# A change to a kernel

A Trainium2 kernel in raw Bass. Each change is traced through the code before it is run; then its result is given, and at the end why.

## The inputs

From the reference program:

~~~python
kernel_name = 'mk_vit_tower_d1_tok_img768_r4_afa6cb'
~~~

The reference program's inputs, by name, type and shape:

~~~text
x: float32 [8, 3, 128, 128]
L0_tok_ln_gamma: float32 [3840]
L0_tok_ln_beta: float32 [3840]
L0_tok_w: float32 [3840, 192]
L0_tok_b: float32 [192]
L0_attn_qkv_w: float32 [576, 192]
L0_attn_qkv_b: float32 [576]
L0_attn_out_w: float32 [192, 192]
L0_attn_out_b: float32 [192]
L0_ffn_router_w: float32 [8, 192]
L0_ffn_w1: float32 [8, 192, 768]
L0_ffn_b1: float32 [8, 768]
L0_ffn_w2: float32 [8, 768, 192]
L0_ffn_b2: float32 [8, 192]
~~~

## The kernel

This version passes the check below. Parts that the changes do not touch are left out, as marked.

~~~python
from contextlib import ExitStack
import concourse.bass as bass
from concourse import mybir
F32 = mybir.dt.float32
F32R = mybir.dt.float32r
U32 = mybir.dt.uint32
ALU = mybir.AluOpType
ACT = mybir.ActivationFunctionType
AX_X = mybir.AxisListType.X
P = 128
PATCH = 16
LN_EPS = 1e-5
HEADS = 12
STRIDE = 8
NEG = -1e30
def vit_tower(nc, x, tok_gamma, tok_beta, tok_w, tok_b, qkv_w, qkv_b, out_w, out_b,
              router_w, w1, b1, w2, b2, out):
    B, C, IMG, _ = x.shape
    D = tok_w.shape[1]
    E, _, F = w1.shape
    GRID = IMG // PATCH
    S = GRID * GRID
    T = B * S
    TT = T // P
    HD = D // HEADS
    NK = S // STRIDE
    SHIFTS = 5
    FEAT = SHIFTS * C * PATCH * PATCH
    QR = PATCH // 2
    REM = D - P
    FC = F // P
    SPAN = 3 * D + D + E
    OUT0, ROUT0 = 3 * D, 4 * D
    WROWS = 96
    HALO = 112
    NX = 8
    LMH = 2 * D + 2
    HIGH0 = D + 2
    STAGE = 2 * F + FC * D
    assert (D, HD, S, T, E, F) == (192, 16, 64, 512, 8, 768)
    with ExitStack() as ctx:
        def sb(name, shape, dt=F32):
            return ctx.enter_context(nc.sbuf_tensor(name, shape, dt))
        def sem(name):
            return ctx.enter_context(nc.semaphore(name))
        ps = ctx.enter_context(nc.psum_tensor("ps", [P, 8, 512], F32))
# ... lines 47 to 124 left out
        qkv = shifted[:, 0:TT * 5 * D].rearrange("p (t n) -> p t n", t=TT)
        kv = qkv[:, :, D:].rearrange("p t (s n) -> p t s n", s=2)
        vbd = shifted[:, TT * 5 * D:TT * 5 * D + B * D].rearrange("p (b n) -> p b n", b=B)
        G, TG = 2, 2 * P
        prod = halo[:, 0:4 * D].rearrange("p (r s n) -> p r s n", r=2, s=2)
# ... lines 130 to 135 left out
        NS = NK + 2
# ... lines 137 to 148 left out
        NG = 4
# ... lines 150 to 154 left out
        oh = sb("oh", [P, 2, TT, E])
        gs = sb("gs", [P, 4, TT])
        gates = sb("gates", [P, TT, E])
        gt = halo[0:E, 0:T].rearrange("e (t p) -> e t p", t=TT)
        lgt = halo[0:E, T:2 * T]
        d_img, d_gb, d_halo_w, d_rows, d_small, d_bqk, d_out = (
            sem(n) for n in ("d_img", "d_gb", "d_halo_w", "d_rows", "d_small", "d_bqk", "d_out"))
        d_wsh = [[sem(f"d_wsh{half}_{s}") for s in range(SHIFTS)] for half in range(2)]
        d_stage = [sem("d_stage0"), sem("d_stage1")]
        d_prev = [sem(f"d_prev{t}") for t in range(TT)]
        c_edge, c_pick, c_halo0, c_gath0, c_pool, c_band, c_shiftm, c_ones, c_mask, c_euler = (
            sem(n) for n in ("c_edge", "c_pick", "c_halo0", "c_gath0", "c_pool", "c_band", "c_shiftm", "c_ones",
                             "c_mask", "c_euler"))
        s_gbps, s_gb, s_m, s_gather = (sem(n) for n in ("s_gbps", "s_gb", "s_m", "s_gather"))
        s_tile = [sem(f"s_tile{c}") for c in range(C)]
        s_xt, s_xhi, s_xlo, s_xsq, s_sqsum = (sem(n) for n in ("s_xt", "s_xhi", "s_xlo", "s_xsq", "s_sqsum"))
        s_ht, s_hcopy, s_hedge, s_hhi, s_hlo, s_hsq = (
            sem(n) for n in ("s_ht", "s_hcopy", "s_hedge", "s_hhi", "s_hlo", "s_hsq"))
        s_merge, s_whi, s_wlo, s_wbeta = (sem(n) for n in ("s_merge", "s_whi", "s_wlo", "s_wbeta"))
        s_wdup, s_watps, s_wathi, s_watlo = (sem(n) for n in ("s_wdup", "s_watps", "s_wathi", "s_watlo"))
        s_beta, s_bias, s_emb, s_sumsq, s_meansq = (sem(n) for n in ("s_beta", "s_bias", "s_emb", "s_sumsq", "s_meansq"))
        s_stat, s_pow, s_u, s_urow = (sem(n) for n in ("s_stat", "s_pow", "s_u", "s_urow"))
        s_t1, s_t2, s_h, s_hb = (sem(n) for n in ("s_t1", "s_t2", "s_h", "s_hb"))
        s_bn, s_mv, s_ve, s_rs, s_n, s_ndup = (sem(n) for n in ("s_bn", "s_mv", "s_ve", "s_rs", "s_n", "s_ndup"))
        s_nt, s_nhi, s_nlo = (sem(n) for n in ("s_nt", "s_nhi", "s_nlo"))
        s_qt, s_qtsb, s_kst, s_ktsb, s_kbd = (sem(n) for n in ("s_qt", "s_qtsb", "s_kst", "s_ktsb", "s_kbd"))
        s_vssb, s_vps, s_vbd = (sem(n) for n in ("s_vssb", "s_vps", "s_vbd"))
        s_first, s_tok, s_vtok, s_qk = (sem(n) for n in ("s_first", "s_tok", "s_vtok", "s_qk"))
        s_prod, s_near, s_sps, s_sc, s_mx, s_sub, s_exp, s_rden = (
            sem(n) for n in ("s_prod", "s_near", "s_sps", "s_sc", "s_mx", "s_sub", "s_exp", "s_rden"))
        s_ptps, s_pt, s_pv, s_nvp, s_nv, s_pvn, s_ao, s_aodup = (
            sem(n) for n in ("s_ptps", "s_pt", "s_pv", "s_nvp", "s_nv", "s_pvn", "s_ao", "s_aodup"))
        s_vbias, s_row, s_at, s_ahi, s_alo, s_op, s_h2 = (
            sem(n) for n in ("s_vbias", "s_row", "s_at", "s_ahi", "s_alo", "s_op", "s_h2"))
        s_n2t, s_n2hi, s_n2lo = (sem(n) for n in ("s_n2t", "s_n2hi", "s_n2lo"))
        s_rl, s_rlsb, s_rt, s_gsub, s_gexp, s_gtop, s_gidx, s_gate = (
            sem(n) for n in ("s_rl", "s_rlsb", "s_rt", "s_gsub", "s_gexp", "s_gtop", "s_gidx", "s_gate"))
        s_gtps, s_gt, s_b2, s_b2add = (sem(n) for n in ("s_gtps", "s_gt", "s_b2", "s_b2add"))
        s_mm1, s_gelu, s_ghi, s_glo, s_mm2 = (sem(n) for n in ("s_mm1", "s_gelu", "s_ghi", "s_glo", "s_mm2"))
        s_w1hi, s_w2hi, s_w1m, s_w1lo, s_w2lo = (
            sem(n) for n in ("s_w1hi", "s_w2hi", "s_w1m", "s_w1lo", "s_w2lo"))
        s_evl, s_acc, s_dve = (sem(n) for n in ("s_evl", "s_acc", "s_dve"))
        block = ctx.enter_context(nc.Block())
        XB = [1, 2, 3, 4, 5, 6]
        HB = [1, 2, 3, 4]
        WB = [5, 6, 5, 6]
        EMB0, SQB, UB, BETAB = 1, 7, 0, 7
        BETA0 = 300
        SQ0 = 256
        NTB, QB, KB, VB, SB = (5, 6), 7, 6, (6, 1, 2, 3), (4, 7)
        PTB, PVB, ATB, OB, N2B = (6, 2), (0, 1), (3, 4), (5, 6), (7, 4)
        RB = 5
        EARLY = 2
        LAG = 3
        HPB = [0, 1, 2, 3]
        GTB = HPB[(2 * FC - LAG - 1) % 4]
        AB = [4, 5, 6, 7]
        WGROUPS = [(0, 0, 4, 0), (1, 0, 4, 0), (0, 4, 4, 384), (1, 4, 4, 384)]
        XGROUPS = 2 * C
        def gather_halo(k):
            px = img.rearrange("p c q (w x) -> p w c q x", x=PATCH)
            q_edge = QR - 1 if k == 0 else 0
            nc.vector.tensor_copy(halo_g[:, k, 1:GRID, 0:3 * QR].rearrange("p w (c q) -> p w c q", c=C),
                                  px[:, 0:GRID - 1, :, :, PATCH - 1]).then_inc(s_gather, 1)
            nc.vector.tensor_copy(halo_g[:, k, 0:GRID - 1, 3 * QR:6 * QR].rearrange("p w (c q) -> p w c q", c=C),
                                  px[:, 1:GRID, :, :, 0]).then_inc(s_gather, 1)
            nc.vector.tensor_copy(halo_g[:, k, :, 64:HALO].rearrange("p w (c x) -> p w c x", c=C),
                                  px[:, :, :, q_edge, :]).then_inc(s_gather, 1)
        GATHERS = 3
        def retile(copy_op, c):
            copy_op(tiles[c], img[:, c].rearrange("p q (w x) -> p w q x", x=PATCH)).then_inc(s_tile[c], 1)
        def split_low(pool, e, slot):
            st, ws = staged[slot], wsplit[slot]
            pool.wait_ge(s_w1hi, e * 2 + 1)
            nc.gpsimd.tensor_tensor(ws[:, W1L:W1L + F], st[:, 0:F], ws[:, W1H:W1H + F].bitcast(F32),
                                    ALU.subtract).then_inc(s_w1m, 1)
            pool.wait_ge(s_w1m, e + 1)
            pool.wait_ge(s_w1hi, e * 2 + 2)
            nc.gpsimd.tensor_tensor(ws[REM:P, W1R:W1R + F], st[REM:P, F:2 * F],
                                    ws[REM:P, W1R:W1R + F].bitcast(F32), ALU.subtract).then_inc(s_w1lo, 1)
            pool.wait_ge(s_w1lo, e + 1)
            pool.wait_ge(s_w2hi, e * 2 + 2)
            w2v = ws[:, W2S:].rearrange("p (c n) -> p c n", c=FC)
            nc.gpsimd.tensor_tensor(w2v[:, :, 0:D], st[:, 2 * F:].rearrange("p (c n) -> p c n", c=FC),
                                    w2v[:, :, D:].bitcast(F32), ALU.subtract).then_inc(s_w2lo, 1)
        def copy(o, a):
            return nc.scalar.activation(o, a, ACT.Copy)
        def split_high(slot, part):
            st, ws = staged[slot], wsplit[slot]
            if part < 2:
                to = (W1H, W1R)[part]
                copy(ws[:, to:to + F], st[:, part * F:(part + 1) * F]).then_inc(s_w1hi, 1)
            else:
                c = slice((part - 2) * FC // 2, (part - 1) * FC // 2)
                copy(ws[:, W2S:].rearrange("p (c n) -> p c n", c=FC)[:, c, D:],
                     st[:, 2 * F:].rearrange("p (c n) -> p c n", c=FC)[:, c]).then_inc(s_w2hi, 1)
        def small_dmas(sp):
            def every(ap):
                return ap.unsqueeze(0).broadcast_to([P, ap.shape[0]])
# ... lines 254 to 267 left out
        SMALL_DMAS, BQK_DMAS = 4, 8
        def triple(dst, x_of, w_of, x_stationary):
            order = ((0, 0), (0, 1), (1, 0), (2, 2), (3, 2)) if x_stationary else \
                ((0, 0), (1, 0), (0, 1), (2, 2), (3, 2))
            for n, (a, b) in enumerate(order):
                lhs, rhs = (x_of(a), w_of(b)) if x_stationary else (w_of(b), x_of(a))
                mm = nc.tensor.matmul(dst, lhs, rhs, start=(n == 0), stop=(n == 4))
            return mm
        HALO_W_DMAS = 3 * C
        def load_expert(sp, e, slot):
            st = staged[slot]
            w1e, w2e = w1[bass.ds(e, 1)], w2[bass.ds(e, 1)]
            sp.dma_start(st[:, 0:F], w1e[:, 0:P, :].rearrange("o p f -> (o p) f")).then_inc(d_stage[slot], 16)
            for half in range(2):
                sp.dma_start(st[half * REM:half * REM + REM, F:2 * F],
                             w1e[:, P:D, :].rearrange("o p f -> (o p) f")).then_inc(d_stage[slot], 16)
            sp.dma_start(st[:, 2 * F:].rearrange("p (c n) -> p c n", c=FC),
                         w2e.rearrange("o (c p) n -> (o p) c n", p=P)).then_inc(d_stage[slot], 16)
        STAGE_DMAS = 4
        @block.sync
        def _(sp):
# ... lines 289 to 292 left out
            OFF = [0, 1, -1, PATCH, -PATCH]
# ... lines 294 to 305 left out
                sp.dma_start(w_halo[QR * (C + c):QR * (C + c + 1)], pv[:, PATCH - 1, 2, c]).then_inc(d_halo_w, 16)
                above_below = bass.AP(tensor=tok_w.tensor, offset=(3 * C + c) * D,
                                      ap=[[SHIFTS * C * D, PATCH], [last_row * D, 2], [1, D]])
                sp.dma_start(w_halo[64 + PATCH * c:64 + PATCH * (c + 1)], above_below).then_inc(d_halo_w, 16)
            small_dmas(sp)
            sp.wait_ge(s_xt, XGROUPS)
            load_expert(sp, 0, 0)
            sp.wait_ge(s_ht, 4)
            load_expert(sp, 1, 1)
            for t in range(TT):
                sp.wait_ge(s_qk, t + 1)
                sp.wait_ge(s_vtok, t + 1)
                if t == 0:
                    sp.wait_ge(s_first, 1)
                sp.dma_start(kv[1:P, t, 1], kv[0:P - 1, t, 0]).then_inc(d_prev[t], 16)
                if t > 0:
                    sp.dma_start(kv[0:1, t, 1], kv[P - 1:P, t - 1, 0]).then_inc(d_prev[t], 16)
            with sp.Fori(1, E // 2) as i:
                for slot in range(2):
                    sp.wait_ge(s_w1lo, i * 2 + slot - 1)
                    sp.wait_ge(s_w2lo, i * 2 + slot - 1)
                    load_expert(sp, i * 2 + slot, slot)
            for t in range(TT):
                sp.wait_ge(s_acc, E * TT + t + 1)
                sp.dma_start(out[t * 2:t * 2 + 2].rearrange("b s d -> (b s) d"),
                             acc[:, t]).then_inc(d_out, 16)
            sp.wait_ge(d_out, 16 * TT)
        @block.gpsimd
        def _(pool):
            nc.gpsimd.memset(gb_nat[:, :, 2, :], 1.0).then_inc(c_ones, 1)
            step = [0]
            def then(ins):
                step[0] += 1
                ins.then_inc(c_pool, 1)
                pool.wait_ge(c_pool, step[0])
            then(nc.gpsimd.memset(band[:], 0.0))
            then(nc.gpsimd.affine_select(out=band[:], in_=band[:], compare_op=ALU.not_equal, fill=1.0,
                                         base=BAND0, pattern=[[-1, 432]], channel_multiplier=1))
            nc.gpsimd.tensor_copy(from_right[:], band[:, BAND0 + 1:BAND0 + 1 + P]).then_inc(c_band, 1)
            then(nc.gpsimd.tensor_copy(from_left[:], band[:, BAND0 - 1:BAND0 - 1 + P]))
            pool.wait_ge(c_band, 1)
            nc.gpsimd.memset(from_right[:, :].rearrange("p (q x) -> p q x", x=PATCH)[:, :, PATCH - 1:PATCH],
                             0.0).then_inc(c_shiftm, 1)
# ... lines 349 to 351 left out
            for pick, base, per in ((pick_left, PICK0 * PATCH, PATCH),
                                    (pick_right, PICK0 * PATCH - (PATCH - 1), PATCH),
                                    (pick_last, PICK0 - (P - PATCH), 1)):
                nc.gpsimd.affine_select(out=pick, in_=pick, compare_op=ALU.not_equal, fill=1.0, base=base,
                                        pattern=[[-per, PICKW]], channel_multiplier=1).then_inc(c_pick, 1)
            pool.wait_ge(c_pick, 3)
            nc.gpsimd.memset(pick_last[:, 0:PICK0], 0.0).then_inc(c_pick, 1)
            nc.gpsimd.memset(halo_g, 0.0).then_inc(c_gath0, 1)
# ... lines 360 to 394 left out
            for c in range(1, C):
                pool.wait_ge(s_xsq, 2 * c + 2)
                for half in range(2):
                    if c > 1:
                        pool.wait_ge(s_sqsum, 2 * (c - 2) + half + 1)
                    nc.gpsimd.tensor_tensor(sq[:, 0, half], sq[:, 0, half], sq[:, c, half],
                                            ALU.add).then_inc(s_sqsum, 1)
            pool.wait_ge(s_hsq, 1)
            nc.gpsimd.tensor_tensor(sq_halo[0:HALO, 0], sq_halo[0:HALO, 0], sq_halo[0:HALO, 1],
                                    ALU.add).then_inc(s_sqsum, 1)
            split_low(pool, 0, 0)
            pool.wait_ge(s_wbeta, 4 * SHIFTS)
            pool.wait_ge(s_merge, 2 * C * SHIFTS)
            nc.gpsimd.memset(kv[0:1, 0, 1], 0.0).then_inc(s_first, 1)
            def rstd(which, g):
                pool.wait_ge(s_ve, which * G + g + 1)
                nc.gpsimd.tensor_tensor(rs[:, which, 2 * g:2 * g + 2], ve[:, which, 2 * g:2 * g + 2],
                                        neg_half[:, 0:2], ALU.pow).then_inc(s_rs, 1)
            pool.wait_ge(c_ones, 3)
            for g in range(G):
                ts = slice(2 * g, 2 * g + 2)
                pool.wait_ge(s_stat, g + 1)
                nc.gpsimd.tensor_tensor(st4[:, 5, ts], st4[:, 4, ts], neg_half[:, ts], ALU.pow).then_inc(s_pow, 1)
                if g == 0:
                    rstd(0, 0)
            rstd(0, 1)
            pool.wait_ge(s_row, 1)
            pool.wait_ge(s_h, TT)
            pool.wait_ge(s_watps, 4)
            nc.gpsimd.tensor_tensor(hb[:], h[:], const_row[:, :].unsqueeze(1).broadcast_to([P, TT, D]),
                                    ALU.add).then_inc(s_hb, 1)
            def near_values(g):
                ts = slice(2 * g, 2 * g + 2)
                pool.wait_ge(s_exp, g + 1)
                for s in range(2):
                    nc.gpsimd.tensor_tensor(part_sum[g][:, s].rearrange("p t (g d) -> p t g d", d=HD),
                                            kv[:, ts, s, D:].rearrange("p t (g d) -> p t g d", d=HD),
                                            pr[:, ts, NK + s].unsqueeze(3).broadcast_to([P, 2, HEADS, HD]),
                                            ALU.mult).then_inc(s_nvp, 1)
                pool.wait_ge(s_nvp, 2 * g + 2)
                nc.gpsimd.tensor_tensor(part_sum[g][:, 0], part_sum[g][:, 0], part_sum[g][:, 1],
                                        ALU.add).then_inc(s_nv, 1)
            pool.wait_ge(s_vtok, TT)
            near_values(0)
            near_values(1)
            rstd(1, 0)
            rstd(1, 1)
            pool.wait_ge(c_euler, 1)
            pool.wait_ge(s_gsub, 1)
            nc.gpsimd.tensor_tensor(gs[:, 1], euler[:], gs[:, 0], ALU.pow).then_inc(s_gexp, 1)
            split_low(pool, 1, 1)
            with pool.Fori(1, E // 2) as i:
                for slot in range(2):
                    split_low(pool, i * 2 + slot, slot)
        @block.scalar
        def _(act):
            gv = tok_gamma.rearrange("(h p k) -> p h k", h=2, k=SHIFTS * C)
            bv = tok_beta.rearrange("(h p k) -> p h k", h=2, k=SHIFTS * C)
            act.dma_start(gb_nat[:, :, 0, :], gv).then_inc(d_gb, 16)
            act.dma_start(gb_nat[:, :, 1, :], bv).then_inc(d_gb, 16)
            act.wait_ge(d_img, 16 * B)
            retile(copy, 1)
            for g in range(XGROUPS):
                c, wh = g // 2, g % 2
                act.wait_ge(s_xt, g + 1)
                src = ps[:, XB[g], :].rearrange("p (w r k) -> p k r w", w=4, k=2)
                for out_t, s_done in ((xh, s_xhi), (sq, s_xsq))[c == C - 1:]:
# ... lines 462 to 465 left out
                    dst = dst.rearrange("p k (r w) -> p k r w", w=GRID)[:, :, :, 4 * wh:4 * wh + 4]
                    nc.scalar.activation(dst, src, ACT.Copy if out_t is xh else ACT.Square).then_inc(s_done, 1)
            for k in range(2):
                for wh in range(2):
                    act.wait_ge(s_ht, 2 * k + wh + 1)
                    src = ps[:, HB[2 * k + wh], :].rearrange("p (w b y h) -> p h b y w", w=4, b=B, h=2)
                    dst = x_halo[:, k].rearrange("p (b y w) -> p b y w", b=B, y=GRID)[:, :, :, 4 * wh:4 * wh + 4]
                    copy(dst[0:64], src[0:64, k]).then_inc(s_hcopy, 1)
                    to, of = ((1, 0), (0, 1))[k]
                    rows = GRID - 1
# ... lines 476 to 481 left out
            copy(wraw[:, 0:8, D:], wraw[:, 0:8, P:D]).then_inc(s_wdup, 1)
            copy(wraw[0:E, 8, D:], wraw[0:E, 8, P:D]).then_inc(s_wdup, 1)
            for half in range(2):
                act.wait_ge(s_merge, C * SHIFTS * (half + 1))
                copy(wlmh[:, half * C:half * C + C, HIGH0:], w_sum[:, half]).then_inc(s_whi, 1)
            act.wait_ge(s_merge, 2 * C * SHIFTS + 2)
            copy(wlmh[0:HALO, 2 * C:NX, HIGH0:], wm_halo[0:HALO]).then_inc(s_whi, 1)
            for n, (rem, _, _, col) in enumerate(WGROUPS):
                act.wait_ge(s_watps, n + 1)
                width = 384 if col == 0 else SPAN - 384
                copy(wat[:, 2 if rem else 0, col:col + width], ps[:, WB[n], 0:width]).then_inc(s_wathi, 1)
                if n == 1:
                    act.wait_ge(d_stage[0], 16 * STAGE_DMAS)
                    split_high(0, 0)
                    split_high(0, 1)
            copy(b1t[:], ps[:, WB[3], 400:400 + E * FC]).then_inc(s_wathi, 1)
            split_high(0, 2)
            split_high(0, 3)
            act.wait_ge(s_emb, 1)
            copy(u_part[:], ps[:, UB, 0:D]).then_inc(s_u, 1)
            act.wait_ge(s_beta, 1)
            copy(bias_row[:], ps[:, BETAB, 0:D]).then_inc(s_bias, 1)
            def high_parts(g, ps_ready, banks, dst, done):
                act.wait_ge(ps_ready, g + 1)
                copy(dst[:, 0:4:2, g * TG:(g + 1) * TG],
                     ps[:, banks[g], :].rearrange("p (k t) -> p k t", k=2)).then_inc(done, 1)
            def transposed_q(g):
                cols = slice(g * TG, (g + 1) * TG)
                act.wait_ge(s_qt, g + 1)
                nc.scalar.activation(qt[:, 0, cols], ps[:, QB, 0:TG], ACT.Identity,
                                     bias=bqk[:, 0:1]).then_inc(s_qtsb, 1)
                nc.scalar.activation(qt[0:REM, 1, cols], ps[0:REM, QB, TG:2 * TG], ACT.Identity,
                                     bias=bqk[0:REM, 1:2]).then_inc(s_qtsb, 1)
            def token_major(t):
                act.wait_ge(s_tok, t + 1)
                copy(kv[:, t, 0, D:], ps[:, 3 * (t % 2) + 2, 0:D]).then_inc(s_vtok, 1)
            def exponentials(g):
                act.wait_ge(s_sub, g + 1)
                nc.scalar.activation(pr[:, 2 * g:2 * g + 2], sc[:, 2 * g:2 * g + 2], ACT.Exp,
                                     scale=float(HD) ** -0.5).then_inc(s_exp, 1)
            def transposed_p(g):
                act.wait_ge(s_ptps, g + 1)
                copy(ptsb[:, g * TG:(g + 1) * TG], ps[0:WROWS, PTB[g], 0:TG]).then_inc(s_pt, 1)
            def last_columns_again(which, g, dst):
                for t in (2 * g, 2 * g + 1):
                    act.wait_ge(s_n, which * TT + t + 1)
                    copy(dst[:, t, D:], dst[:, t, P:D]).then_inc(s_ndup, 1)
            last_columns_again(0, 0, n1)
            high_parts(0, s_nt, NTB, nt, s_nhi)
            last_columns_again(0, 1, n1)
            act.wait_ge(d_bqk, 16 * BQK_DMAS)
            transposed_q(0)
            high_parts(1, s_nt, NTB, nt, s_nhi)
            token_major(0)
            act.wait_ge(s_kst, 1)
            nc.scalar.activation(kts[:, 0], ps[:, KB, 0:S], ACT.Identity, bias=bqk[:, 2:3]).then_inc(s_ktsb, 1)
            nc.scalar.activation(kts[0:REM, 1], ps[0:REM, KB, S:2 * S], ACT.Identity,
                                 bias=bqk[0:REM, 3:4]).then_inc(s_ktsb, 1)
            copy(v_s[:], ps[0:S, KB, 2 * S:2 * S + D]).then_inc(s_vssb, 1)
            token_major(1)
            transposed_q(1)
            token_major(2)
            token_major(3)
            exponentials(0)
            transposed_p(0)
            exponentials(1)
            transposed_p(1)
            for g in range(G):
                act.wait_ge(s_ao, g + 1)
                copy(ao[:, 2 * g:2 * g + 2, D:], ao[:, 2 * g:2 * g + 2, P:D]).then_inc(s_aodup, 1)
                high_parts(g, s_at, ATB, aot, s_ahi)
            for g in range(G):
                last_columns_again(1, g, n2)
                high_parts(g, s_n2t, N2B, n2t, s_n2hi)
            nc.scalar.activation(table_in[:], neg_half[:, 0:1], ACT.Gelu)
            def pair(i, last):
                for j in range(2 * FC):
                    k, f, slot = i * (2 * FC) + j, j % FC, j // FC
                    act.wait_ge(s_mm1, k + 1)
                    nc.scalar.activation(gf[:, j % NG], ps[:, HPB[j % 4], :], ACT.Gelu,
                                         bias=b1t[:, bass.ds(k, 1)]).then_inc(s_gelu, 1)
                    act.wait_ge(s_gelu, k + 1)
                    copy(g_hi[:, j % NG], gf[:, j % NG]).then_inc(s_ghi, 1)
                    if last and slot == 1:
                        continue
                    if f == 1:
                        act.wait_ge(d_stage[1 - slot], (i + 1 + slot) * (16 * STAGE_DMAS))
                    if 1 <= f <= 4:
                        split_high(1 - slot, f - 1)
# ... lines 571 to 574 left out
        def _(pe):
# ... lines 576 to 578 left out
            pe.wait_ge(c_shiftm, 2)
            def shift(n):
                return band[:, BAND0 + n:BAND0 + n + P]
            dst = ps[:, 0, 0:2 * (SHIFTS - 1) * 9].rearrange("p (h s k) -> p s h k", h=2, s=SHIFTS - 1)
# ... lines 583 to 625 left out
            def rows(ch):
                return slice(0, P if ch < 2 * C else HALO)
            def embed(ch, t):
                tok = slice(t * P, (t + 1) * P)
                nc.tensor.matmul(ps[:, EMB0 + t, 0:LMH], xh[rows(ch), ch, tok], wlmh[rows(ch), ch, :],
                                 start=(ch == 0), stop=False)
                return nc.tensor.matmul(ps[:, EMB0 + t, D:LMH], xl[rows(ch), ch, tok], wlmh[rows(ch), ch, D:],
                                        start=False, stop=(ch == NX - 1))
            def weight_sums(ch):
                return nc.tensor.matmul(ps[:, UB, 0:LMH], ones_r[rows(ch), :], wlmh[rows(ch), ch, :],
                                        start=(ch == 0), stop=(ch == NX - 1))
# ... lines 637 to 701 left out
            def transposes(g, src, ready, count, banks, done, again=None):
                for r in range(2):
                    for n in range(2):
                        t = 2 * g + n
                        if r == 0:
                            pe.wait_ge(ready, count(t))
                        elif again:
                            pe.wait_ge(again, count(t))
                        mm = nc.tensor.transpose(ps[:, banks[g], r * TG + n * P:r * TG + (n + 1) * P],
                                                 src[:, t, r * P:(r + 1) * P], ident)
                mm.then_inc(done, 1)
# ... lines 713 to 720 left out
            def nx(cols):
                return lambda a: nt[:, a, cols]
            def wx_(cols):
                return lambda b: wat[:, b, cols]
            def transposed_q(g):
                cols = slice(g * TG, (g + 1) * TG)
                triple(ps[:, QB, 0:TG], nx(cols), wx_(slice(0, P)), False)
                triple(ps[:, QB, TG:2 * TG], nx(cols), wx_(slice(P, 2 * P)), False).then_inc(s_qt, 1)
            def token_major(t):
                b0 = 3 * (t % 2)
                if t >= 2:
                    pe.wait_ge(s_qk, t - 1)
                    pe.wait_ge(s_vtok, t - 1)
                own = slice(t * P, (t + 1) * P)
                triple(ps[:, b0, 0:2 * D], nx(own), wx_(slice(0, 2 * D)), True)
                triple(ps[:, b0 + 2, 0:D], nx(own), wx_(slice(2 * D, 3 * D)), True).then_inc(s_tok, 1)
            transposes(0, n1, s_n, lambda t: t + 1, NTB, s_nt, s_ndup)
            pe.wait_ge(s_stat, 1)
            pe.wait_ge(s_urow, 2)
            pe.wait_ge(s_nhi, 1)
            pe.wait_ge(s_nlo, 1)
            transposed_q(0)
            transposes(1, n1, s_n, lambda t: t + 1, NTB, s_nt, s_ndup)
            pe.wait_ge(s_h, 2)
            pe.wait_ge(s_row, 1)
            token_major(0)
# ... lines 747 to 750 left out
            triple(ps[:, KB, S:2 * S], nx(strided), wx_(slice(D + P, D + 2 * P)), False)
            triple(ps[0:S, KB, 2 * S:2 * S + D], nx(strided), wx_(slice(2 * D, 3 * D)), True).then_inc(s_kst, 1)
            pe.wait_ge(s_h, TT)
            token_major(1)
            pe.wait_ge(s_qtsb, 2)
            transposed_q(1)
            def strided_scores(g):
                pe.wait_ge(s_qtsb, 2 * g + 2)
                pe.wait_ge(s_kbd, 2)
                for b in range(4 * g, 4 * g + 4):
                    tok = slice(b * S, (b + 1) * S)
                    rows = slice(b % 2 * S, (b % 2 + 1) * S)
                    c0 = b // 2 % 2 * HEADS * NK
                    nc.tensor.matmul(ps[rows, SB[g], c0:c0 + 64], qt[:, 0, tok],
                                     kbd_a[:, b].rearrange("p g j -> p (g j)"), start=True, stop=True)
                    mm = nc.tensor.matmul(ps[rows, SB[g], c0 + 64:c0 + 96], qt[0:REM, 1, tok],
                                          kbd_b[0:REM, b].rearrange("p g j -> p (g j)"), start=True, stop=True)
                mm.then_inc(s_sps, 1)
            def repeated_v(n):
                for b in (2 * n, 2 * n + 1):
                    mm = nc.tensor.matmul(ps[0:WROWS, VB[n], (b % 2) * D:(b % 2 + 1) * D],
                                          key_rep[:, b].rearrange("p j g -> p (j g)"), v_s[:], start=True, stop=True)
                mm.then_inc(s_vps, 1)
            strided_scores(0)
            token_major(2)
            pe.wait_ge(s_vssb, 1)
            repeated_v(0)
            token_major(3)
            strided_scores(1)
            repeated_v(1)
            pe.wait_ge(s_vtok, 3)
            repeated_v(2)
            pe.wait_ge(s_qk, TT)
            pe.wait_ge(s_vtok, TT)
            repeated_v(3)
            for g in range(G):
                pe.wait_ge(s_vbd, 2 * g + 2)
                pe.wait_ge(s_exp, g + 1)
                for n in range(2):
                    mm = nc.tensor.transpose(ps[0:WROWS, PTB[g], n * P:(n + 1) * P],
                                             pr[:, 2 * g + n, 0:NK].rearrange("p j g -> p (j g)"), ident)
                mm.then_inc(s_ptps, 1)
                pe.wait_ge(s_pt, g + 1)
# ... lines 794 to 809 left out
            def layer1(i, j):
                ws = wsplit[j // FC]
                c0 = (j % FC) * P
                if j % FC == 0:
                    pe.wait_ge(s_w1m, i * 2 + j // FC + 1)
                    pe.wait_ge(s_w1lo, i * 2 + j // FC + 1)
                triple(ps[:, HPB[j % 4], :], lambda a: n2t[:, a, :],
                       lambda b: ws[:, offs[b] + c0:offs[b] + c0 + P], False).then_inc(s_mm1, 1)
# ... lines 818 to 852 left out
            def gated_biases():
                for t in range(TT):
                    nc.tensor.matmul(ps[:, HPB[t // 2], (t % 2) * D:(t % 2 + 1) * D], gt[:, t], b2sb[:],
                                     start=True, stop=True).then_inc(s_b2, 1)
# ... lines 857 to 878 left out
        def _(dve):
            def tt(o, a, b, op):
                return nc.vector.tensor_tensor(o, a, b, op)
# ... lines 882 to 912 left out
                def part(tensor):
                    return tensor[:, c:2 * C:C, :].rearrange("p k (r w) -> p k r w", w=GRID)[
                        :, :, :, 4 * wh:4 * wh + 4]
# ... lines 916 to 955 left out
            def link(ins):
                n_chain[0] += 1
                ins.then_inc(s_dve, 1)
                dve.wait_ge(s_dve, n_chain[0])
# ... lines 960 to 962 left out
            def small_low_parts(groups):
                for n in groups:
                    rem, _, _, col = WGROUPS[n]
                    width = 384 if col == 0 else SPAN - 384
                    dve.wait_ge(s_wathi, n + 1 + (n == 3))
                    rows = slice(REM, P) if rem else slice(0, P)
                    tt(wat[rows, 2 if rem else 1, col:col + width], ps[rows, WB[n], 0:width],
                       wat[rows, 2 if rem else 0, col:col + width].bitcast(F32), ALU.subtract).then_inc(s_watlo, 1)
            def beta_rows(s, count):
                last = C - 1
                for half, c, before in ((1, last, 2), (1, 0, 4), (0, last, 2), (1, 1, 4)):
                    src, bet = wsh[:, s, half, c * D:(c + 1) * D], gb[:, half, s, C + c:C + c + 1]
                    if s == 0 and half == 1:
                        ins = nc.vector.tensor_scalar(w_beta[:, c], src, bet, None, ALU.mult)
                    else:
                        dve.wait_ge(s_wbeta, count + 1 - before)
                        ins = nc.vector.scalar_tensor_tensor(out=w_beta[:, c], in0=src, scalar=bet, in1=w_beta[:, c],
                                                             op0=ALU.mult, op1=ALU.add)
                    ins.then_inc(s_wbeta, 1)
                    count += 1
# ... lines 983 to 994 left out
            def bias():
                dve.wait_ge(s_bias, 1)
                tt(bias_row[:], ps[:, BETAB, BETA0:BETA0 + D], bias_row[:], ALU.add).then_inc(s_urow, 1)
            def patch_statistics(g):
                ts = slice(2 * g, 2 * g + 2)
                dve.wait_ge(s_emb, g + 2)
                link(nc.vector.tensor_scalar(st4[:, 0, ts].unsqueeze(2), ps[:, EMB0 + 2 * g:EMB0 + 2 * g + 2, D:D + 1],
                                             -1.0 / FEAT, None, ALU.mult))
                dve.wait_ge(s_meansq, 1)
                link(tt(st4[:, 2, ts], st4[:, 0, ts], st4[:, 0, ts], ALU.mult))
                link(tt(st4[:, 3, ts], st4[:, 1, ts], st4[:, 2, ts], ALU.subtract))
                nc.vector.tensor_scalar(st4[:, 4, ts], st4[:, 3, ts], LN_EPS, None, ALU.add).then_inc(s_stat, 1)
            def less_mean(g):
                for t in (2 * g, 2 * g + 1):
                    nc.vector.scalar_tensor_tensor(out=t_a[:, t], in0=u_sum[:], scalar=st4[:, 0, t:t + 1],
                                                   in1=ps[:, EMB0 + t, HIGH0:LMH], op0=ALU.mult,
                                                   op1=ALU.add).then_inc(s_t1, 1)
                for t in (2 * g, 2 * g + 1):
                    dve.wait_ge(s_t1, t + 1)
                    tt(t_a[:, t], t_a[:, t], ps[:, EMB0 + t, 0:D], ALU.add).then_inc(s_t2, 1)
            def embedding(g):
                dve.wait_ge(s_pow, g + 1)
                for t in (2 * g, 2 * g + 1):
                    dve.wait_ge(s_t2, t + 1)
                    nc.vector.scalar_tensor_tensor(out=h[:, t], in0=t_a[:, t], scalar=st4[:, 5, t:t + 1],
                                                   in1=bias_row[:], op0=ALU.mult, op1=ALU.add).then_inc(s_h, 1)
            def statistics(which, g, src, ready, count):
                for t in (2 * g, 2 * g + 1):
                    dve.wait_ge(ready, count(t))
                    nc.vector.bn_stats(bn[:, which, t], src[:, t]).then_inc(s_bn, 1)
                for t in (2 * g, 2 * g + 1):
                    dve.wait_ge(s_bn, which * TT + t + 1)
                    nc.vector.bn_aggr(mv[:, which, t], bn[:, which, t]).then_inc(s_mv, 1)
                dve.wait_ge(s_mv, which * TT + 2 * g + 2)
                nc.vector.tensor_scalar(ve[:, which, 2 * g:2 * g + 2].unsqueeze(2), mv[:, which, 2 * g:2 * g + 2, 1:2],
                                        LN_EPS, None, ALU.add).then_inc(s_ve, 1)
            def normalised(which, g, src, dst):
                dve.wait_ge(s_rs, which * G + g + 1)
                for t in (2 * g, 2 * g + 1):
                    nc.vector.tensor_scalar(dst[:, t, 0:D], src[:, t], mv[:, which, t, 0:1],
                                            rs[:, which, t:t + 1], ALU.subtract, ALU.mult).then_inc(s_n, 1)
            def low_parts(g, hi_ready, banks, dst, done):
                dve.wait_ge(hi_ready, g + 1)
                cols = slice(g * TG, (g + 1) * TG)
                tt(dst[:, 1:4:2, cols], ps[:, banks[g], :].rearrange("p (k t) -> p k t", k=2),
                   dst[:, 0:4:2, cols].bitcast(F32), ALU.subtract).then_inc(done, 1)
# ... lines 1041 to 1054 left out
            dve.wait_ge(s_vbias, 1)
            dve.wait_ge(d_rows, 16 * 3)
            tt(const_row[:], ps[:, UB, 0:D], outb_row[:], ALU.add).then_inc(s_row, 1)
            low_parts(1, s_nhi, NTB, nt, s_nlo)
            def biased_q_k(t):
                dve.wait_ge(s_tok, t + 1)
                tt(qkv[:, t, 0:2 * D], ps[:, 3 * (t % 2), 0:2 * D], qkvb_row[:, 0:2 * D], ALU.add).then_inc(s_qk, 1)
            def near_scores(t):
                dve.wait_ge(s_qk, t + 1)
                dve.wait_ge(d_prev[t], 16 * (1 if t == 0 else 2))
                tt(prod[:, t % 2], kv[:, t, :, 0:D], qkv[:, t, 0:D].unsqueeze(1).broadcast_to([P, 2, D]),
                   ALU.mult).then_inc(s_prod, 1)
                dve.wait_ge(s_prod, t + 1)
                nc.vector.tensor_reduce(sc[:, t, NK:],
                                        prod[:, t % 2].rearrange("p s (g d) -> p s g d", d=HD), AX_X,
                                        ALU.add).then_inc(s_near, 1)
            def key_blocks():
                dve.wait_ge(s_ktsb, 2)
                for kbd, m, n, gs_ in ((kbd_a, P, 0, 8), (kbd_b, REM, 1, 4)):
                    tt(kbd[0:m],
                       kts[0:m, n].rearrange("p (b j) -> p b j", b=B).unsqueeze(2).broadcast_to([m, B, gs_, NK]),
                       head_of_row[0:m, 0:gs_].unsqueeze(1).unsqueeze(3).broadcast_to([m, B, gs_, NK]),
                       ALU.mult).then_inc(s_kbd, 1)
            def v_blocks(n):
                dve.wait_ge(s_vps, n + 1)
                tt(vbd[0:WROWS, 2 * n:2 * n + 2].rearrange("p b (g d) -> p b g d", d=HD),
                   ps[0:WROWS, VB[n], 0:2 * D].rearrange("p (b g d) -> p b g d", b=2, d=HD),
                   head_of_key[0:WROWS, :].unsqueeze(1).unsqueeze(3).broadcast_to([WROWS, 2, HEADS, HD]),
                   ALU.mult).then_inc(s_vbd, 1)
            def scores(g):
                ts = slice(2 * g, 2 * g + 2)
                m4 = mask[:, :].unsqueeze(1).unsqueeze(3).broadcast_to([P, 2, NS, HEADS])
                dve.wait_ge(s_sps, g + 1)
                dve.wait_ge(s_near, 2 * g + 2)
                tt(sc[:, ts, 0:NK], ps[:, SB[g], 0:2 * HEADS * NK]
                   .rearrange("p (t g j) -> p t j g", t=2, j=NK), m4[:, :, 0:NK], ALU.add).then_inc(s_sc, 1)
                tt(sc[:, ts, NK:], sc[:, ts, NK:], m4[:, :, NK:], ALU.add).then_inc(s_sc, 1)
                dve.wait_ge(s_sc, 2 * g + 2)
                nc.vector.tensor_reduce(mx[:, ts], sc[:, ts].rearrange("p t s g -> p t g s"), AX_X,
                                        ALU.max).then_inc(s_mx, 1)
                dve.wait_ge(s_mx, g + 1)
                tt(sc[:, ts], sc[:, ts], mx[:, ts].unsqueeze(2).broadcast_to([P, 2, NS, HEADS]),
                   ALU.subtract).then_inc(s_sub, 1)
            def denominators(g):
                ts = slice(2 * g, 2 * g + 2)
                dve.wait_ge(s_exp, g + 1)
                link(nc.vector.tensor_reduce(den[:, ts], pr[:, ts].rearrange("p t s g -> p t g s"), AX_X, ALU.add))
                nc.vector.reciprocal(rden[:, ts], den[:, ts]).then_inc(s_rden, 1)
            def outputs(g):
                ts = slice(2 * g, 2 * g + 2)
                acc_g = part_sum[g]
                dve.wait_ge(s_pv, g + 1)
                dve.wait_ge(s_nv, g + 1)
                tt(acc_g[:, 1], acc_g[:, 0], ps[:, PVB[g], 0:2 * D].rearrange("p (t n) -> p t n", t=2),
                   ALU.add).then_inc(s_pvn, 1)
                dve.wait_ge(s_pvn, g + 1)
                dve.wait_ge(s_rden, g + 1)
                tt(ao[:, ts, 0:D].rearrange("p t (g d) -> p t g d", d=HD),
                   acc_g[:, 1].rearrange("p t (g d) -> p t g d", d=HD),
                   rden[:, ts].unsqueeze(3).broadcast_to([P, 2, HEADS, HD]), ALU.mult).then_inc(s_ao, 1)
# ... lines 1115 to 1135 left out
            def residual(g):
                dve.wait_ge(s_hb, 1)
                dve.wait_ge(s_op, g + 1)
                ts = slice(2 * g, 2 * g + 2)
                tt(h2[:, ts], hb[:, ts], ps[:, OB[g], 0:2 * D].rearrange("p (t n) -> p t n", t=2),
                   ALU.add).then_inc(s_h2, 1)
                statistics(1, g, h2, s_h2, lambda t: t // 2 + 1)
# ... lines 1143 to 1148 left out
            def two_largest():
                dve.wait_ge(s_rt, 1)
                nc.vector.tensor_copy(lg[:, :, :], ps[:, 7, 0:TT * E].rearrange("p (t e) -> p t e", t=TT))\
                    .then_inc(s_acc, TT)
                dve.wait_ge(s_acc, TT)
                for t in range(TT):
                    nc.vector.max(top[:, t], lg[:, t]).then_inc(s_gtop, 1)
                dve.wait_ge(s_gtop, TT)
                tt(gs[:, 0], top[:, :, 1], top[:, :, 0], ALU.subtract).then_inc(s_gsub, 1)
            def their_experts():
                for t in range(TT):
                    nc.vector.max_index(topi[:, t], top[:, t], lg[:, t]).then_inc(s_gidx, 1)
                dve.wait_ge(s_gidx, TT)
                link(nc.vector.tensor_copy(topf[:], topi[:]))
                iota3 = iota_e[:, :].unsqueeze(1).broadcast_to([P, TT, E])
                for n in range(2):
                    link(tt(oh[:, n], iota3, topf[:, :, n:n + 1].broadcast_to([P, TT, E]), ALU.is_equal))
            def gate_values():
                dve.wait_ge(s_gexp, 1)
                link(nc.vector.tensor_scalar(gs[:, 0], gs[:, 1], 1.0, None, ALU.add))
                link(nc.vector.reciprocal(gs[:, 2], gs[:, 0]))
                link(tt(gs[:, 3], gs[:, 1], gs[:, 2], ALU.mult))
                for n in range(2):
                    link(tt(oh[:, n], oh[:, n], gs[:, 2 + n].unsqueeze(2).broadcast_to([P, TT, E]), ALU.mult))
                tt(gates[:], oh[:, 0], oh[:, 1], ALU.add).then_inc(s_gate, 1)
                dve.wait_ge(s_gate, 1)
            def add_biases():
                dve.wait_ge(s_gtps, 1)
                nc.vector.tensor_copy(gt[:], ps[0:E, GTB, :].rearrange("e (t p) -> e t p", t=TT)).then_inc(s_gt, 1)
                for t in range(TT):
                    dve.wait_ge(s_b2, t // 2 * 2 + 2)
                    tt(acc[:, t], acc[:, t], ps[:, HPB[t // 2], (t % 2) * D:(t % 2 + 1) * D],
                       ALU.add).then_inc(s_b2add, 1)
                dve.wait_ge(s_b2add, TT)
            def low_hidden(i, j):
                dve.wait_ge(s_ghi, i * (2 * FC) + j + 1)
                tt(g_lo[:, j % NG], gf[:, j % NG], g_hi[:, j % NG].bitcast(F32), ALU.subtract).then_inc(s_glo, 1)
            def add_expert(e):
                for t0 in range(0, TT, 2):
                    for t in (t0, t0 + 1):
                        dve.wait_ge(s_mm2, e * (FC * TT) + (FC - 1) * TT + t + 1)
                        nc.vector.scalar_tensor_tensor(out=t_a[:, t], in0=ps[:, AB[t], 0:D],
                                                       scalar=gates[:, t, bass.ds(e, 1)], in1=acc[:, t],
                                                       op0=ALU.mult, op1=ALU.add).then_inc(s_evl, 1)
                    for t in (t0, t0 + 1):
                        dve.wait_ge(s_evl, e * TT + t + 1)
                        nc.vector.scalar_tensor_tensor(out=acc[:, t], in0=ps[:, AB[t], D:2 * D],
                                                       scalar=gates[:, t, bass.ds(e, 1)], in1=t_a[:, t],
                                                       op0=ALU.mult, op1=ALU.add).then_inc(s_acc, 1)
            def pair(i, last):
                for slot in range(2):
                    for j in range(LAG, FC + LAG):
                        if j == FC + LAG - 2:
                            if last and slot == 1:
                                add_biases()
                            add_expert(i * 2 + slot)
                        if not (last and slot == 1 and j >= FC):
                            low_hidden(i, slot * FC + j)
# ... lines 1207 to 1217 left out
_INS = ["x", "L0_tok_ln_gamma", "L0_tok_ln_beta", "L0_tok_w", "L0_tok_b", "L0_attn_qkv_w", "L0_attn_qkv_b",
        "L0_attn_out_w", "L0_attn_out_b", "L0_ffn_router_w", "L0_ffn_w1", "L0_ffn_b1", "L0_ffn_w2", "L0_ffn_b2"]
def kernel(**inputs):
# ... lines 1221 to 1225 left out
    for name in _INS:
        a = np.ascontiguousarray(inputs[name])
        arrays[f"in_{name}"] = a
        args.append(nc.dram_tensor(f"in_{name}", a.shape, mybir.dt.from_np(a.dtype), kind="ExternalInput").ap())
# ... lines 1230 to 1232 left out
    out = nc.dram_tensor("out", (b, s, d), F32, kind="ExternalOutput").ap()
# ... lines 1234 to 1237 left out
~~~

## The check

Each version is built for the chip and then run in the instruction-level simulator with its race detector on. The run must end, and the outputs must be finite and agree with the reference within bounds. A version can fail by a data race, a semaphore race, a deadlock, NaN or inf, wrong values, a read of memory that it has not written, or a refusal by the build. The simulator fills memory that was never written with NaN and refuses most reads of bytes that still belong to an earlier tile. The race detector takes semaphore waits and drains, with what follows from them, as order. Queue order serves between TensorE's matmuls and transposes, except in the row-tile case below; on another engine it does not order a compute instruction's write after an earlier compute instruction's read, whatever the distance. It also counts as data races, when nothing orders them, two engines on one PSUM bank and 32-partition quadrant, reads included; two matmuls from different row tiles of one tiling mode into one bank and quadrant; and two Pool instructions in which different Q7 cores both read or both write the same 16 partitions, the cores being counted from each operand's start partition. A wait on an engine's compute instruction covers its earlier compute instructions. Most reads of SBUF or PSUM bytes last written under another tensor's name are refused, padding included.

## Change 1, to the kernel above

~~~diff
--- before.py
+++ after.py
@@ -161,7 +161,7 @@
             sem(n) for n in ("d_img", "d_gb", "d_halo_w", "d_rows", "d_small", "d_bqk", "d_out"))
         d_wsh = [[sem(f"d_wsh{half}_{s}") for s in range(SHIFTS)] for half in range(2)]
         d_stage = [sem("d_stage0"), sem("d_stage1")]
-        d_prev = [sem(f"d_prev{t}") for t in range(TT)]
+        s_prevps, s_vprev = sem("s_prevps"), sem("s_vprev")
         c_edge, c_pick, c_halo0, c_gath0, c_pool, c_band, c_shiftm, c_ones, c_mask, c_euler = (
             sem(n) for n in ("c_edge", "c_pick", "c_halo0", "c_gath0", "c_pool", "c_band", "c_shiftm", "c_ones",
                              "c_mask", "c_euler"))
@@ -179,9 +179,9 @@
         s_nt, s_nhi, s_nlo = (sem(n) for n in ("s_nt", "s_nhi", "s_nlo"))
         s_qt, s_qtsb, s_kst, s_ktsb, s_kbd = (sem(n) for n in ("s_qt", "s_qtsb", "s_kst", "s_ktsb", "s_kbd"))
         s_vssb, s_vps, s_vbd = (sem(n) for n in ("s_vssb", "s_vps", "s_vbd"))
-        s_first, s_tok, s_vtok, s_qk = (sem(n) for n in ("s_first", "s_tok", "s_vtok", "s_qk"))
-        s_prod, s_near, s_sps, s_sc, s_mx, s_sub, s_exp, s_rden = (
-            sem(n) for n in ("s_prod", "s_near", "s_sps", "s_sc", "s_mx", "s_sub", "s_exp", "s_rden"))
+        s_tok, s_vtok, s_qk = (sem(n) for n in ("s_tok", "s_vtok", "s_qk"))
+        s_own, s_prod, s_near, s_sps, s_sc, s_mx, s_sub, s_exp, s_rden = (
+            sem(n) for n in ("s_own", "s_prod", "s_near", "s_sps", "s_sc", "s_mx", "s_sub", "s_exp", "s_rden"))
         s_ptps, s_pt, s_pv, s_nvp, s_nv, s_pvn, s_ao, s_aodup = (
             sem(n) for n in ("s_ptps", "s_pt", "s_pv", "s_nvp", "s_nv", "s_pvn", "s_ao", "s_aodup"))
         s_vbias, s_row, s_at, s_ahi, s_alo, s_op, s_h2 = (
@@ -201,7 +201,8 @@
         EMB0, SQB, UB, BETAB = 1, 7, 0, 7
         BETA0 = 300
         SQ0 = 256
-        NTB, QB, KB, VB, SB = (5, 6), 7, 6, (6, 1, 2, 3), (4, 7)
+        NTB, QB, KB, VB, SB = (5, 6), 7, 6, (0, 2, 3, 5), (6, 7)
+        PREVB = (1, 4)
         PTB, PVB, ATB, OB, N2B = (6, 2), (0, 1), (3, 4), (5, 6), (7, 4)
         RB = 5
         EARLY = 2
@@ -312,14 +313,6 @@
             load_expert(sp, 0, 0)
             sp.wait_ge(s_ht, 4)
             load_expert(sp, 1, 1)
-            for t in range(TT):
-                sp.wait_ge(s_qk, t + 1)
-                sp.wait_ge(s_vtok, t + 1)
-                if t == 0:
-                    sp.wait_ge(s_first, 1)
-                sp.dma_start(kv[1:P, t, 1], kv[0:P - 1, t, 0]).then_inc(d_prev[t], 16)
-                if t > 0:
-                    sp.dma_start(kv[0:1, t, 1], kv[P - 1:P, t - 1, 0]).then_inc(d_prev[t], 16)
             with sp.Fori(1, E // 2) as i:
                 for slot in range(2):
                     sp.wait_ge(s_w1lo, i * 2 + slot - 1)
@@ -403,9 +396,6 @@
             nc.gpsimd.tensor_tensor(sq_halo[0:HALO, 0], sq_halo[0:HALO, 0], sq_halo[0:HALO, 1],
                                     ALU.add).then_inc(s_sqsum, 1)
             split_low(pool, 0, 0)
-            pool.wait_ge(s_wbeta, 4 * SHIFTS)
-            pool.wait_ge(s_merge, 2 * C * SHIFTS)
-            nc.gpsimd.memset(kv[0:1, 0, 1], 0.0).then_inc(s_first, 1)
             def rstd(which, g):
                 pool.wait_ge(s_ve, which * G + g + 1)
                 nc.gpsimd.tensor_tensor(rs[:, which, 2 * g:2 * g + 2], ve[:, which, 2 * g:2 * g + 2],
@@ -435,6 +425,7 @@
                 nc.gpsimd.tensor_tensor(part_sum[g][:, 0], part_sum[g][:, 0], part_sum[g][:, 1],
                                         ALU.add).then_inc(s_nv, 1)
             pool.wait_ge(s_vtok, TT)
+            pool.wait_ge(s_vprev, TT)
             near_values(0)
             near_values(1)
             rstd(1, 0)
@@ -515,6 +506,9 @@
             def token_major(t):
                 act.wait_ge(s_tok, t + 1)
                 copy(kv[:, t, 0, D:], ps[:, 3 * (t % 2) + 2, 0:D]).then_inc(s_vtok, 1)
+            def previous_v(t):
+                act.wait_ge(s_prevps, t + 1)
+                copy(kv[:, t, 1, D:], ps[:, PREVB[t % 2], D:2 * D]).then_inc(s_vprev, 1)
             def exponentials(g):
                 act.wait_ge(s_sub, g + 1)
                 nc.scalar.activation(pr[:, 2 * g:2 * g + 2], sc[:, 2 * g:2 * g + 2], ACT.Exp,
@@ -540,8 +534,12 @@
             copy(v_s[:], ps[0:S, KB, 2 * S:2 * S + D]).then_inc(s_vssb, 1)
             token_major(1)
             transposed_q(1)
+            previous_v(0)
             token_major(2)
+            previous_v(1)
             token_major(3)
+            previous_v(2)
+            previous_v(3)
             exponentials(0)
             transposed_p(0)
             exponentials(1)
@@ -734,6 +732,14 @@
                 own = slice(t * P, (t + 1) * P)
                 triple(ps[:, b0, 0:2 * D], nx(own), wx_(slice(0, 2 * D)), True)
                 triple(ps[:, b0 + 2, 0:D], nx(own), wx_(slice(2 * D, 3 * D)), True).then_inc(s_tok, 1)
+            def previous_k_v(t):
+                pe.wait_ge(s_qk, t + 1)
+                pe.wait_ge(s_vtok, t + 1)
+                if t >= 2:
+                    pe.wait_ge(s_prod, t - 1)
+                    pe.wait_ge(s_vprev, t - 1)
+                nc.tensor.matmul(ps[:, PREVB[t % 2], 0:2 * D], shift(-1), kv[:, t, 0], start=True, stop=True)\
+                    .then_inc(s_prevps, 1)
             transposes(0, n1, s_n, lambda t: t + 1, NTB, s_nt, s_ndup)
             pe.wait_ge(s_stat, 1)
             pe.wait_ge(s_urow, 2)
@@ -771,17 +777,18 @@
                     mm = nc.tensor.matmul(ps[0:WROWS, VB[n], (b % 2) * D:(b % 2 + 1) * D],
                                           key_rep[:, b].rearrange("p j g -> p (j g)"), v_s[:], start=True, stop=True)
                 mm.then_inc(s_vps, 1)
+            previous_k_v(0)
+            pe.wait_ge(s_vssb, 1)
             strided_scores(0)
             token_major(2)
-            pe.wait_ge(s_vssb, 1)
+            previous_k_v(1)
+            token_major(3)
+            previous_k_v(2)
             repeated_v(0)
-            token_major(3)
+            repeated_v(1)
             strided_scores(1)
-            repeated_v(1)
-            pe.wait_ge(s_vtok, 3)
+            previous_k_v(3)
             repeated_v(2)
-            pe.wait_ge(s_qk, TT)
-            pe.wait_ge(s_vtok, TT)
             repeated_v(3)
             for g in range(G):
                 pe.wait_ge(s_vbd, 2 * g + 2)
@@ -1061,9 +1068,10 @@
                 tt(qkv[:, t, 0:2 * D], ps[:, 3 * (t % 2), 0:2 * D], qkvb_row[:, 0:2 * D], ALU.add).then_inc(s_qk, 1)
             def near_scores(t):
                 dve.wait_ge(s_qk, t + 1)
-                dve.wait_ge(d_prev[t], 16 * (1 if t == 0 else 2))
-                tt(prod[:, t % 2], kv[:, t, :, 0:D], qkv[:, t, 0:D].unsqueeze(1).broadcast_to([P, 2, D]),
-                   ALU.mult).then_inc(s_prod, 1)
+                tt(prod[:, t % 2, 0], kv[:, t, 0, 0:D], qkv[:, t, 0:D], ALU.mult).then_inc(s_own, 1)
+                dve.wait_ge(s_prevps, t + 1)
+                tt(prod[:, t % 2, 1], ps[:, PREVB[t % 2], 0:D], qkv[:, t, 0:D], ALU.mult).then_inc(s_prod, 1)
+                dve.wait_ge(s_own, t + 1)
                 dve.wait_ge(s_prod, t + 1)
                 nc.vector.tensor_reduce(sc[:, t, NK:],
                                         prod[:, t % 2].rearrange("p s (g d) -> p s g d", d=HD), AX_X,
~~~

### Trace

1. Hunks in order.
 - Semaphores: `d_prev` goes; `s_prevps`, `s_vprev` and `s_own` come; `s_first` goes.
 - Banks: `VB` becomes (0, 2, 3, 5), `SB` becomes (6, 7), and `PREVB = (1, 4)` is new.
 - Sync: the DMAs that filled `kv[:, t, 1]` are removed.
 - Pool: the memset of `kv[0:1, 0, 1]` and its waits on `s_wbeta` and `s_merge` are removed; `pool.wait_ge(s_vprev, TT)` is added before `near_values(0)`.
 - ACT: `previous_v(t)` copies `ps[:, PREVB[t % 2], D:2 * D]` into `kv[:, t, 1, D:]`; four calls are placed among the `token_major` calls and before `exponentials(0)`.
 - PE: `previous_k_v(t)` multiplies `shift(-1)` by `kv[:, t, 0]` into bank `PREVB[t % 2]`; scores, repeated V and waits are reordered.
 - DVE: `near_scores` is split into an own product from SBUF and a previous-token product read from PSUM.

2. Is the shift right? `band` is 1 where `BAND0 + p - j == 0`. Column i of `shift(-1)` is j = BAND0 - 1 + i, so it is 1 at p = i - 1. Thus out[1] = row 0, out[64] = row 63, out[127] = row 126, and out[0] = 0. The removed DMA wrote `kv[1:P, t, 1]` from `kv[0:P - 1, t, 0]`, the same mapping. Row 0 for t > 0 formerly took the last row of tile t-1. With S = 64, rows 0 and 64 each start an image, where no previous token belongs. The mask lines are not printed; a zero in row 0 is at least finite.

3. Is the new matmul legal? K = 128, M = 128, N = 2 * 192 = 384 fp32 columns, which is 1536 bytes and fits one 2 KiB bank. It has `start=True, stop=True`. The declarations of `band` and `shifted` are left out, so their dtypes are not checked. The moving operand needs K from DVE and V from ACT: `pe.wait_ge(s_qk, t + 1)` and `pe.wait_ge(s_vtok, t + 1)` cover both.

4. Does any reader still want `kv[:, t, 1, 0:D]`, which nothing now writes? `near_scores` takes previous K from PSUM. `near_values` reads `kv[:, ts, s, D:]` only, and for s = 1 those columns come from `previous_v`. The new wait `s_vprev` ≥ 4 covers all four copies, and the unwritten K half is not read in the printed lines.

5. What did the removed Pool waits protect? `kv` lies in `shifted`, which had an earlier use. ACT now writes `kv[:, t, 1, D:]`. ACT has already passed `act.wait_ge(s_merge, 2 * C * SHIFTS + 2)`, which includes the merges, and its `previous_v(0)` follows `s_beta`, itself the product of `w_beta`. The lines of PE that wait on `s_wbeta` are left out. Nothing printed points to a fault here.

6. Do the new bank numbers collide with earlier or later tenants on PE?
 - Bank 6, `strided_scores(0)`: the former tenant is KB, read by ACT for `kts` and `v_s`. The moved `pe.wait_ge(s_vssb, 1)` is the last of those three copies, so all are covered.
 - Bank 1, `previous_k_v(0)`: formerly embedding tile 0. `pe.wait_ge(s_h, TT)` precedes it.
 - Bank 4, `previous_k_v(1)`: embedding tile 3, the same wait.
 - Bank 0, `repeated_v(0)`: DVE read it in `biased_q_k(2)`; `previous_k_v(2)` waits `s_qk` ≥ 3 just before.
 - Bank 2, `repeated_v(1)`: ACT read it for V of tile 2; `s_vtok` ≥ 3 is waited in the same place.
 - Banks 3 and 5, `repeated_v(2)` and `(3)`: `previous_k_v(3)` waits `s_qk` ≥ 4 and `s_vtok` ≥ 4.
 - Bank 7, `strided_scores(1)`: `s_qtsb` ≥ 4 covers ACT's reads of QB.
 - Bank 6, probability transposes of group 0: `s_exp` ≥ 1 follows the scores' subtraction, hence DVE's read.

 Every PE write here has a wait behind the reads it displaces.

7. Reuse of PREVB across tiles: `previous_k_v(2)` rewrites bank 1 after `s_prod` ≥ 1 and `s_vprev` ≥ 1; `previous_k_v(3)` rewrites bank 4 after both reach 2. DVE's read and ACT's read of the old contents are each finished. This orders PE against both readers, but says nothing about the readers against one another.

8. So are the two readers ordered against one another? For t = 0, PE raises `s_prevps` to 1 after filling bank 1 on all 128 partitions. Then:
 - ACT: `act.wait_ge(s_prevps, t + 1)` and `copy(kv[:, t, 1, D:], ps[:, PREVB[t % 2], D:2 * D])` reads bank 1, columns 192 to 383.
 - DVE: `dve.wait_ge(s_prevps, t + 1)` and `tt(prod[:, t % 2, 1], ps[:, PREVB[t % 2], 0:D], ...)` reads bank 1, columns 0 to 191.

 Both cover the four quadrants of the same bank. The PSUM page of the Trainium skill states that ScalarE and VectorE on one bank and quadrant collide even when both only read and their columns are disjoint. The check counts exactly this as a data race.

9. Could some other wait order them indirectly? ACT to DVE first: DVE would have to wait on something that follows `previous_v(0)`. In `near_scores(0)` the waits are `s_qk` ≥ 1 and `s_prevps` ≥ 1, neither of them ACT's. The DVE call order is left out, but ACT's next products are V of tile 2 and onward. On PE, the first consumer of `s_vtok` ≥ 3 or `s_vprev` is `previous_k_v(2)`, and that also waits `s_prod` ≥ 1, which is this very DVE read. `s_vprev` reaches Pool only for `near_values`, which also needs `s_exp`, itself behind the scores. So nothing after `previous_v(0)` can reach DVE before its read. DVE to ACT: ACT would have to wait on `s_prod` or a successor of it before `previous_v(0)`; it waits only on `s_prevps` ≥ 1, raised before DVE's read. Both directions are open whatever the hidden call order is.

10. The same holds at t = 1 in bank 4, since `previous_v(1)` waits `s_prevps` ≥ 2 only. The passing code's `token_major` keeps DVE on bank `b0` and ACT on bank `b0 + 2`; the new function puts both halves in one bank.

11. Remaining places. `prod[:, t % 2, 0]` at t = 2 overwrites what `tensor_reduce` of t = 0 read: DVE has waited `s_prod` ≥ 2, from an instruction after that reduction, so it is ordered. The final reduction waits both `s_own` and `s_prod`. Operand rules: the PSUM product has one PSUM and one SBUF input, which VectorE allows.

12. Deadlock: ACT runs `previous_v(0)`, V of tile 2, `previous_v(1)`, V of tile 3, then `previous_v(2)` and `(3)`. PE issues `previous_k_v(0)`, tile 2, `previous_k_v(1)`, tile 3, `previous_k_v(2)`: no ACT wait precedes its PE producer in a cycle. DVE's unseen order of `near_scores`, `key_blocks` and `v_blocks` could matter, and cannot be judged from the printed lines.

13. Weighing: values, lifetimes and PE reuse look sound. The one fault is the pair of unordered reads of bank 1 (and 4) by ScalarE and VectorE, present from the first tile under every schedule. The forecast is that the race detector will report a PSUM bank conflict between `previous_v` and `near_scores`.

Verdict before the run: it fails with a data race (chance of passing: 4 in 100).

### Result

The version failed with a data race.

~~~text
PsumBankConflict: PSUM bank conflict (core 0): Activation READ(ps) and the earlier DVE READ(ps) both use PSUM bank 1, partitions 0-31, and nothing orders them: the earlier instruction is DVE instruction #138 and engine Activation is only synchronized with DVE instructions through #133.
Prior Instruction I-1896 : DVE TensorTensor wait:S[s_prevps]>=1 out=[dt.float32@halo_set+192:[[2048, 128], [1, 192]]] in=[dt.float32@ps_set+512:[[4096, 128], [1, 192]], dt.float32@shifted_set:[[5760, 128], [1, 192]]] op=AluOpType.mult  update:S[s_prod]++1
Current Instruction I-460 : ACT Activation wait:S[s_prevps]>=1 out=[dt.float32@shifted_set+768:[[5760, 128], [1, 192]]] in=[dt.float32@ps_set+704:[[4096, 128], [1, 192]], 0, 1, 0] func=ActivationFunctionType.Copy  update:S[s_vprev]++1
  F
~~~

## Trying a fix

Step 8 found this fault: I-1896 is the previous-token product in `near_scores(0)`, and I-460 the `previous_v(0)` copy, both in bank 1. Activation knows DVE through #133, not #138. DVE needs to wait for the copy, which adds no cycle whatever its hidden call order.

~~~diff
--- before.py
+++ after.py
@@ -1071,4 +1071,5 @@
                 tt(prod[:, t % 2, 0], kv[:, t, 0, 0:D], qkv[:, t, 0:D], ALU.mult).then_inc(s_own, 1)
                 dve.wait_ge(s_prevps, t + 1)
+                dve.wait_ge(s_vprev, t + 1)
                 tt(prod[:, t % 2, 1], ps[:, PREVB[t % 2], 0:D], qkv[:, t, 0:D], ALU.mult).then_inc(s_prod, 1)
                 dve.wait_ge(s_own, t + 1)
~~~

DVE now reads each previous-token bank after ACT's copy, in banks 1 and 4 alike. Every ACT wait before `previous_v(t)` is met by PE work issued before `previous_k_v(t)`, which DVE already awaited, so the new wait closes no cycle. The risk is a second fault hidden so far: the reordered PE stream against DVE's left-out call order, or the mask for row 0. That weighs less than the sound bank handovers. Chance of passing: 77 in 100.

The patched version passed the check.

The run confirms that the wait on `s_vprev` removes the conflict in banks 1 and 4 without a deadlock; the patched version was not run on a chip. It cures the fault. DVE's previous-K product can no longer precede ACT's V copy, and its `s_prevps` wait is now implied. The forecast's "Every ACT wait" is false: among others, `d_bqk` and `d_stage[0]` are met by DMAs, and `s_merge` and `s_n` by DVE. PE's earlier waits on `s_qtsb` and `s_ndup` cover these.

## Why change 1 failed

The deciding rule is in the check and in the PSUM page of the Trainium skill: two engines on one bank and quadrant conflict unless something orders them, even when both only read and their columns are disjoint. Before the change the previous row came by DMA into `kv[:, t, 1]` in SBUF, so no PSUM bank was shared.

A chip would be exposed as well: that page reports that overlapping ScalarE and VectorE reads raise `PSUM_COLLISION` and mostly return wrong data. Whether these two overlap in time there is not run.

The trace in hindsight. Step 8 decided it, and step 9 searched both directions for an indirect order and found none, which the message bears out for the direction from DVE to Activation.

Steps 2, 5 and 12 rested partly on left-out lines: the mask, the use of `s_wbeta` on PE, and the order of calls on DVE. The patched version keeps the matmul, the bank numbers, PE's call order and PE's waits on `s_prod`, and it passes. For this check that settles the shift, the zero first row, the dropped Pool waits and step 12's doubt about a deadlock: with one more wait on DVE the run still ends. The trace named no second fault, and the run showed none.

To carry over. When two engines consume a matmul's result from PSUM, as here where a matmul replaces a DMA into SBUF, check that their accesses to one bank and quadrant, reads included, are ordered against each other and not only after the matmul, or give them different banks or quadrants; disjoint columns do not separate them.
